# A change to a kernel

A Trainium2 kernel in raw Bass. Each change is traced through the code before it is run; then its result is given, and at the end why.

## The inputs

From the reference program:

~~~python
kernel_name = 'mk_cond_resid_d4_seqx_r4_44df15'
~~~

The reference program's inputs, by name, type and shape:

~~~text
x: float32 [8, 512, 256]
cond_1024: float32 [8, 256]
L0_cond_Wx: float32 [256, 256]
L0_cond_Wh: float32 [256, 256]
L0_cond_b: float32 [256]
L1_cond_Wx: float32 [256, 1024]
L1_cond_Wh: float32 [256, 1024]
L1_cond_b: float32 [1024]
L2_cond_w_q: float32 [256, 256]
L2_cond_b_q: float32 [256]
L2_cond_w_k: float32 [256, 256]
L2_cond_b_k: float32 [256]
L2_cond_w_v: float32 [256, 256]
L2_cond_b_v: float32 [256]
L2_cond_w_o: float32 [256, 256]
L2_cond_b_o: float32 [256]
L2_cond_w_f1: float32 [256, 1024]
L2_cond_b_f1: float32 [1024]
L2_cond_w_f2: float32 [1024, 256]
L2_cond_b_f2: float32 [256]
L2_cond_w_ada: float32 [256, 1536]
L2_cond_b_ada: float32 [1536]
L3_cond_gate_w: float32 [768, 4]
L3_cond_gate_b: float32 [4]
L3_cond_time_w: float32 [256, 8]
L3_cond_time_b: float32 [8]
L3_cond_ew1: float32 [4, 256, 1024]
L3_cond_eb1: float32 [4, 1024]
L3_cond_ew2: float32 [4, 1024, 256]
L3_cond_eb2: float32 [4, 256]
L3_cond_sw1: float32 [256, 1024]
L3_cond_sb1: float32 [1024]
L3_cond_sw2: float32 [1024, 256]
L3_cond_sb2: float32 [256]
~~~

## The kernel

This version passes the check below. Parts that the changes do not touch are left out, as marked.

~~~python
import itertools
import math
from contextlib import ExitStack
import numpy as np
import concourse.bass as bass
from concourse import mybir
fp32 = mybir.dt.float32
fp16 = mybir.dt.float16
bf16 = mybir.dt.bfloat16
u32 = mybir.dt.uint32
ALU = mybir.AluOpType
ACT = mybir.ActivationFunctionType
AX = mybir.AxisListType
P = 128
NB, T, D = 8, 512, 256
KC = D // P
CH = 16
NCH = T // CH
H, HD = 16, 16
FF = 1024
FC = FF // P
E, TOPK = 4, 2
NQ = T // P
# ... lines 24 to 27 left out
TO_HEADS = beta(HD / 2, 0.5) / beta(D / 2, 0.5)
FROM_HEADS = 1.0 / TO_HEADS
# ... lines 30 to 36 stand in the diff
    def at(self, round_, n=None):
        return self.sem, round_ * self.per + (self.per if n is None else n)
# ... lines 39 to 45 left out
class Recurrence:
    LAG = 8
    SLOTS = T + LAG
    SIGNALS = ("FI", "G", "OR", "XX", "X1", "sFI", "tG", "sO", "tR", "tC", "bFI", "bG", "bOR", "fiT", "gT", "rT", "w", "c",
               "oT", "hL", "hR", "x1", "xx", "x2", "x_in_0", "x_in_1", "x_in_2", "ld_wx0", "ld_wh0", "ld_bias", "ld_r",
               "ld_h", "ld_lstm", "zeroed", "opened")
    def __init__(self, nc, ctx, mem):
        sb = lambda n, s, d=fp32: mem.enter_context(nc.sbuf_tensor(n, s, d))
        ps = lambda n, w: mem.enter_context(nc.psum_tensor(n, [P, 512], fp32))[:, 0:w]
        self.XX = [sb(f"XX_{c}", [P, KC, CH * 2 * NB]) for c in range(3)]
        self.x1, self.x2 = ([sb(f"{n}_{par}", [P, KC, CH * NB]) for par in range(2)] for n in ("x1c", "x2c"))
        self.wx, self.wh = sb("wx", [P, KC, 4, D + D // 4]), sb("wh", [P, KC, 4, D + D // 4])
        self.bias = sb("bias", [P, D + D // 4])
# ... lines 59 to 62 left out
        self.sO, self.oT = sb("sO", [P, 64]), sb("oT", [P, KC, 32])
# ... lines 64 to 67 left out
def recurrences(nc, R, F, A, W):
    sem, LAG, SLOTS, PIECES = R.sem, R.LAG, R.SLOTS, T // 4
# ... lines 70 to 86 left out
    with nc.Block() as block:
        @block.tensor
        def _(pe):
# ... lines 90 to 112 left out
            def inputs_of_group(g, bank, cols, seeded, raises=None):
# ... lines 114 to 117 left out
                pe.wait_ge(sem["x1"], q + 1)
# ... lines 119 to 162 left out
        def _(dve):
# ... lines 164 to 172 left out
            for i in range(SLOTS):
                g, s, n = i // 4, i % 4, i - LAG
                at_pair = 2 * NB * (i % 2)
                if lstm(i):
# ... lines 177 to 189 left out
                    dve.transpose(flat(R.oT), R.sO[:, :]).then_inc(sem["oT"], 1)
                    dve.wait_ge(sem["tC"], n + 1)
                    dve.wait_ge(sem["oT"], n + 1)
# ... lines 193 to 199 left out
                if s == 0 and 0 <= q < PIECES:
# ... lines 201 to 205 left out
                    dve.tensor_tensor(by_step(piece_of(R.x1, q)), halves(inputs(4 * q, 4))[:, :, :, 0, :], four_slots(4 * q, 0), ALU.add).then_inc(sem["x1"], 1)
# ... lines 207 to 211 left out
                if s == 3 and g >= FIRST:
# ... lines 213 to 217 left out
                    dve.tensor_tensor(by_step(piece_of(R.x2, q)), by_step(piece_of(R.x1, q)), four_slots(4 * g, 1), ALU.add).then_inc(sem["x2"], 1)
# ... lines 219 to 222 left out
        def _(act):
            act.dma_start(R.wh[:, :, :, R_], A["wh"][:, :, :, R_]).then_inc(sem["ld_wh0"], 16)
            act.dma_start(R.bias[:, :], A["bias"]).then_inc(sem["ld_bias"], 16)
# ... lines 226 to 228 left out
            def bias_of_pair(m):
                if m < PAIRS:
                    act.copy(R.psOR[m % 2], R.bias[:, O_R]).then_inc(sem["bOR"], 1)
            def bias_of_group(g, bank, cols, raises):
                if 0 <= g - FIRST < PIECES:
                    act.copy(bank[g % 2], R.bias[:, cols]).then_inc(sem[raises], 1)
# ... lines 235 to 241 left out
            for i in range(SLOTS):
# ... lines 243 to 263 left out
                else:
                    if lstm(i):
                        act.wait_ge(sem["oT"], n + 1)
# ... lines 267 to 300 left out
        sb = lambda n, s, d=fp32: ctx.enter_context(nc.sbuf_tensor(n, s, d))
# ... lines 302 to 314 left out
        self.I, self.I16 = sb("I", [P, P]), sb("I16", [P, P], fp16)
        self.of["I"] = self.I
        self.vt = sb("vt", [P, NQ, H, 2 * HD])
        self.ones, self.half, self.mhalf = sb("ones_", [P, P]), sb("half", [P, NQ * 4]), sb("mhalf", [P, NQ])
class AttentionInputs:
# ... lines 320 to 325 left out
        sb = lambda n, s: mem.enter_context(nc.sbuf_tensor(n, s, fp32))
# ... lines 327 to 335 left out
        self.st6, self.mv, self.S = sb("st6r", [P, 6]), sb("mvr", [P, 2]), sb("Sr", [P, 16])
# ... lines 337 to 344 left out
    def at(self, name, chunk, n=None):
        return self.sig[name].at(chunk, n)
# ... lines 347 to 459 left out
    def vector_engine(self, dve):
        C = self.vector
        n, m, d, k, nz, small, e, s1 = (self.S[:, i:i + 1] for i in (0, 1, 5, 6, 8, 9, 10, 13))
        def slot(i):
# ... lines 464 to 466 left out
            if i == 12:
                dve.wait_ge(self.mod_ps, 1)
                dve.tensor_tensor(self.mod[:, :], self.psA[0:NB, 0:2 * E], self.timeb[:, :], ALU.add).then_inc(self.mod_made, 1)
                dve.wait_ge(self.mod_made, 1)
                dve.tensor_scalar(self.mod[:, 0:E], self.mod[:, 0:E], 1.0, None, ALU.add).then_inc(self.mod_made, 1)
# ... lines 472 to 528 left out
    def gpsimd_engine(self, pool):
        W, C, S = self.W, self.gpsimd, self.S
        n, m, a, t, y, d, k, rn, nz, rstd, zz = (S[:, i:i + 1] for i in (0, 1, 2, 3, 4, 5, 6, 7, 8, 14, 15))
        half, mhalf = W.half[:, 0:1], W.mhalf[:, 0:1]
# ... lines 533 to 536 left out
        scaled = lambda out, x, c0, c1: link(pool.tensor_scalar(out, x, c0, c1, ALU.mult, ALU.add))
# ... lines 538 to 544 left out
        for c in range(NCH):
# ... lines 546 to 560 left out
            scaled(t, t, 1.0, -1.0)
# ... lines 562 to 565 left out
            scaled(y, t, 1.0 / 15.0, 1.0 / 13.0)
            for odd in (11.0, 9.0, 7.0, 5.0, 3.0, 1.0):
                scaled(y, y, t, 1.0 / odd)
# ... lines 569 to 573 left out
            scaled(t, t, 1.0, 1e-6)
            both(t, t, mhalf, ALU.pow)
# ... lines 576 to 583 left out
class Stage:
    SIGNALS = {
        "ada25_in": 16, "x_in": 16, "qkv_in": 16, "eb_in": 64, "ew1_in_0": 16, "ew1_in_1": 16, "ew2_in_0": 16, "ew2_in_1": 16, "out": 16,
        "splT_ps": 8, "scores": 32, "av": 16, "O_ps": 4, "tT_ps": KC, "wo_ps": 1,
        "zsT_ps": KC, "u_ps": FC, "ff_ps": 1, "utot_ps": 1, "x3T_ps": KC, "logits": 1, "b6_ps": 1, "eup": STEPS, "edown": STEPS,
        "log2": 1, "squares2": 1, "a_sq": 2, "w_sq": 2, "qkv_sq": NQ, "h_sqrt": 1,
        "hi": 2 * NQ, "splT_act": 3, "exps": 32, "tT_lo": 1, "tanh": 2, "xp": 2 * NQ, "zsT_lo": 1, "u": FC, "u_sq": FC, "x3T_lo": 1,
        "l_exp": 1, "hidden": STEPS, "y_act": 2 * NQ,
# ... lines 592 to 599 stand in the diff
        self.nc, self.W, self.modrow, self.gateb = nc, W.of, W.modrow, W.gateb
        self.PS = [mem.enter_context(nc.psum_tensor(f"bank{i}", [P, 2, 512], fp32)) for i in range(4)]
        self.ada25 = sb("ada25", [P, 4, D])
# ... lines 603 to 609 stand in the diff
        self.x1, self.z, self.w = sb("x1", [P, NQ, D]), sb("z", [P, NQ, D]), sb("w_", [P, NQ, D])
        self.zT = sb("zT", [P, KC, T])
        self.big = sb("big", [P, NQ * 3 * D])
        self.qkv = self.big[:, :].rearrange("p (q a h d) -> p q a h d", q=NQ, a=3, h=H)
        self.spl, self.splT = sb("spl", [P, 2, NQ, H, 4, HD], fp16), sb("splT", [P, 2, H // 2, T], fp16)
        self.vt, self.ones, self.half, self.mhalf, self.I16 = W.vt, W.ones, W.half, W.mhalf, W.I16
# ... lines 616 to 619 left out
        self.oT, self.O = halves[0].rearrange("p (g t) -> p g t", g=H // 4), halves[1].rearrange("p (q h d) -> p q h d", q=NQ, h=H)
        self.hsq = self.spl[:, :, :, :, :, :].rearrange("p a q h s d -> p (a q h s d)").bitcast(fp32)
        self.dump, self.dump_dve, self.uss = sb("dump", [P, 8, D]), sb("dump_dve", [P, D]), sb("uss", [P, T])[:, :]
        self.usq = self.splT[:, :, :, :].rearrange("p a h t -> p (a h t)").bitcast(fp32).rearrange("p (m t) -> p m t", m=FC)
        self.acc, self.S = sb("acc", [P, 8, NQ]), sb("S", [P, 25, NQ])
        self.norm2 = Norm(self.S, sb("mv2", [P, NQ, 2]), sb("st62", [P, NQ, 6]), self.acc[:, 0, :])
        self.hs = sb("hs", [P, 4, NQ, 3 * H])
        self.gin, self.gi, self.gr = sb("gin", [P, 3, KC]), sb("gi", [P, 3, KC]), sb("gr", [1, 64])
        self.gidx, self.g6, self.b6 = sb("gidx", [1, 8], u32), sb("g6", [1, 3 * TOPK]), sb("b6", [P, 3 * TOPK])
        self.wm = sb("wm", [P, TOPK, NQ])
        self.sig = {n: Signal(nc, ctx, "s_" + n, per) for n, per in self.SIGNALS.items()}
        self.chain, self.gate_chain = Chain(nc, ctx, "chain"), Chain(nc, ctx, "gate_chain")
    def bank(self, i):
        return self.PS[i // 2][:, i % 2, :]
    def sem(self, name):
        return self.sig[name].sem
    def expert(self, n):
        return (self.W["sw1"], self.W["sw2"], self.W["sb1"]) if n == 0 else (self.ew1[n - 1], self.ew2[n - 1], self.eb1[:, n - 1, :])
    def y_bank(self, q):
        return self.bank(6 + q // 2)[:, (q % 2) * D:(q % 2 + 1) * D]
def rounds():
    return [(b, b < NB, b > 0) for b in range(NB + 1)]
def tensor_round(pe, M, b, front, experts):
    e, bank, W, I = b - 1, M.bank, M.W, M.W["I"]
    at = lambda name, round_, n=None: M.sig[name].at(round_, n)
    def up(i):
        n, m = divmod(i, FC)
# ... lines 647 to 654 stand in the diff
            pe.wait_ge(*at(f"ew1_in_{n - 1}", e))
        for k in range(KC):
            last = pe.matmul(bank(4 + i % 2), M.expert(n)[0][:, k, m * P:(m + 1) * P], M.x3T[:, k, :], start=k == 0, stop=k == KC - 1)
        last.then_inc(M.sem("eup"), 1)
# ... lines 659 to 683 stand in the diff
            for k in range(KC):
                last = pe.transpose(bank(banks[k])[:, q * P:(q + 1) * P], src[:, q, k * P:(k + 1) * P], I[:, :])
                if q == NQ - 1:
                    last.then_inc(M.sem(done), 1)
# ... lines 688 to 692 left out
    def gate_logits(bk):
        pe.wait_ge(*at("gate_in", e))
        for n in range(3):
            for k in range(KC):
                last = pe.matmul(bank(bk)[0:1, 0:E], M.gi[:, n, k:k + 1], W["gate_w"][:, n * KC + k, :], start=(n, k) == (0, 0), stop=(n, k) == (2, KC - 1))
        last.then_inc(M.sem("logits"), 1)
# ... lines 699 to 714 stand in the diff
                    last = pe.transpose(v16[:, j * 512 + q * P:j * 512 + (q + 1) * P], src, M.I16[:, :])
            last.then_inc(M.sem("splT_ps"), 1)
    units = [(g, kc) for g in range(H // 4) for kc in range(NQ)]
    def scores(n):
        g, kc = units[n]
        for pr in range(2):
            if n:
                pe.wait_ge(*at("exps", b, 2 * (n - 1) + pr + 1))
            elif pr == 0:
                pe.wait_ge(*at("splT_dve", b))
                pe.wait_ge(*at("splT_act", b))
# ... lines 726 to 729 left out
    def values(n):
        g, kc = units[n]
        pe.wait_ge(*at("exps", b, 2 * n + 2))
# ... lines 733 to 739 stand in the diff
            last = pe.matmul(bank(4 + g % 2)[32 * j:32 * j + 32, :], M.vt[:, kc, 4 * g + j, :], M.pexp[:, n % 2, j, :],
                             start=kc == 0, stop=kc == NQ - 1, tile_position=(0, 32 * j))
        last.then_inc(M.sem("av"), 1)
    def back(g):
        pe.wait_ge(*at("oT", b, g + 1))
        if g == 1 and experts:
            pe.wait_ge(*at("b6", e))
        if g >= 2:
            pe.wait_ge(*at("O", b, g - 1))
# ... lines 749 to 780 stand in the diff
                back(g - 1)
# ... lines 782 to 793 stand in the diff
            for k in range(KC):
# ... lines 795 to 812 stand in the diff
        def second(m):
# ... lines 814 to 818 left out
        for m in range(FC):
# ... lines 820 to 822 left out
                last = pe.matmul(bank(m % 2), W["wf1"][:, k, m * P:(m + 1) * P], M.zT[:, k, :], start=k == 0, stop=k == KC - 1)
# ... lines 824 to 838 stand in the diff
    f3 = lambda t: t.rearrange("p a b -> p (a b)")
    C, Gc = M.chain, M.gate_chain
    up = lambda ins, name: ins.then_inc(M.sem(name), 1)
    G = lambda i, m=8: M.gr[:, 8 * i:8 * i + m]
# ... lines 843 to 847 left out
    def gate_input():
        for n, (lo, hi) in enumerate(SEGS):
            if n == 0:
                dve.wait_ge(*at("x3T_lo", e))
                dve.wait_ge(*at("x3T_hi", e))
            Gc.link(dve.tensor_reduce(M.gin[:, n, :], M.x3T[:, :, lo:hi], AX.X, ALU.add))
# ... lines 854 to 859 left out
        Gc.link(dve.tensor_scalar(M.gi[:, 0, :], M.gi[:, 0, :], 1.0 / T, None, ALU.mult))
        dve.wait_ge(Gc.sem, Gc.n)
        up(dve.tensor_scalar(M.gi[:, 1:3, :], M.gi[:, 1:3, :], 1.0 / (T - SEG), None, ALU.mult), "gate_in")
    def gate_logits(bk):
        dve.wait_ge(*at("logits", e))
        Gc.link(dve.tensor_tensor(G(0, E), bank(bk)[0:1, 0:E], M.gateb[:, :], ALU.add))
        dve.wait_ge(Gc.sem, Gc.n)
        Gc.link(dve.tensor_tensor(G(0, E), G(0, E), M.modrow[:, e, 0:E], ALU.mult))
        dve.wait_ge(Gc.sem, Gc.n)
        Gc.link(dve.tensor_tensor(G(0, E), G(0, E), M.modrow[:, e, E:2 * E], ALU.add))
        Gc.link(dve.memset(G(2), -1.0))
        dve.wait_ge(Gc.sem, Gc.n)
        up(dve.tensor_reduce(G(1, 1), G(0, E), AX.X, ALU.max, negate=True), "l_max")
    def gate_choice():
        dve.wait_ge(*at("l_exp", e))
        Gc.link(dve.tensor_reduce(G(3, 1), G(2, E), AX.X, ALU.add))
        dve.wait_ge(Gc.sem, Gc.n)
        Gc.link(dve.reciprocal(G(3, 1), G(3, 1)))
        dve.wait_ge(Gc.sem, Gc.n)
        Gc.link(dve.tensor_scalar(G(2, E), G(2, E), G(3, 1), None, ALU.mult))
        dve.wait_ge(Gc.sem, Gc.n)
        Gc.link(dve.max(G(4), G(2)))
        dve.wait_ge(Gc.sem, Gc.n)
        up(dve.max_index(M.gidx[:, :], G(4), G(2)), "idx")
        Gc.link(dve.tensor_reduce(G(5, 1), G(4, TOPK), AX.X, ALU.add))
        dve.wait_ge(Gc.sem, Gc.n)
        Gc.link(dve.tensor_scalar(G(5, 1), G(5, 1), 1e-8, None, ALU.add))
        dve.wait_ge(Gc.sem, Gc.n)
        Gc.link(dve.reciprocal(G(5, 1), G(5, 1)))
        dve.wait_ge(Gc.sem, Gc.n)
        Gc.link(dve.tensor_scalar(G(4, TOPK), G(4, TOPK), G(5, 1), None, ALU.mult))
        dve.wait_ge(*at("idx", e))
        Gc.link(dve.tensor_copy(G(6), M.gidx[:, :]))
        dve.wait_ge(Gc.sem, Gc.n)
        for n, masked in ((0, 2.0), (1, 1.0)):
            Gc.link(dve.scalar_tensor_tensor(M.g6[:, n * TOPK:(n + 1) * TOPK], G(6, TOPK), masked, G(4, TOPK), ALU.not_equal, ALU.mult))
        up(dve.tensor_copy(M.g6[:, 2 * TOPK:3 * TOPK], G(4, TOPK)), "g6")
    def token_weights(bk):
        dve.wait_ge(*at("b6_ps", e))
        up(dve.tensor_copy(M.b6[:, :], bank(bk)[:, 0:3 * TOPK]), "b6")
        dve.wait_ge(*at("b6", e))
        for n in range(3):
            for s in range(TOPK):
                seg, fac = W["segs"][:, n, :], M.b6[:, n * TOPK + s:n * TOPK + s + 1]
                if n == 0:
                    Gc.link(dve.tensor_scalar(M.wm[:, s, :], seg, fac, None, ALU.mult))
                else:
                    Gc.link(dve.scalar_tensor_tensor(M.wm[:, s, :], seg, fac, M.wm[:, s, :], ALU.mult, ALU.add))
            dve.wait_ge(Gc.sem, Gc.n)
    def move_x3():
        if e:
            dve.wait_ge(*at("out", e - 1))
        up(dve.tensor_tensor(M.x3[:, :, :], M.x1[:, :, :], W["sb2"][:, :].unsqueeze(1).to_broadcast([P, NQ, D]), ALU.add), "x3_moved")
    def expert_biases():
        dve.wait_ge(*at("eb_in", e))
        dve.wait_ge(*at("x3_moved", e))
        for q in range(NQ):
            Gc.link(dve.scalar_tensor_tensor(M.x3[:, q, :], M.eb2[0][:, :], M.wm[:, 0, q:q + 1], M.x3[:, q, :], ALU.mult, ALU.add))
# ... lines 918 to 929 stand in the diff
    def moments(N):
# ... lines 931 to 940 left out
    def log_norm(N, batch):
        dve.wait_ge(*at("pow2", batch, 1))
# ... lines 943 to 952 left out
        centred(N, M.x1, z, M.ada25[:, 2, :], (2, 3))
        dve.wait_ge(*at("log2", batch))
# ... lines 955 to 965 left out
    def normalise(N, za, shift, batch):
        dve.wait_ge(*at("pow2", batch, 2))
# ... lines 968 to 971 left out
    def norm_ratio(N, batch):
        dve.wait_ge(*at("pow2", batch, 3))
# ... lines 974 to 987 left out
    def mobius_factors(X2, nth):
        na, ca, t0, n2, th, be, XY, Y2, den, pp, rr, t1 = (S[:, i, :] for i in (8, 9, 10, 11, 12, 13, 14, 15, 16, 17, 18, 19))
        norms = S[:, 23:25, :]
        dve.wait_ge(*at("pow_m", b, nth + 1))
# ... lines 992 to 1001 left out
        dve.wait_ge(*at("tanh", b, nth + 1))
# ... lines 1003 to 1031 left out
    def head_sums(batch, q):
        dve.wait_ge(*at("qkv_sq", batch, q + 1))
        ins = dve.tensor_reduce(hs[:, 0, q, :], M.hsq[:, q * 768:(q + 1) * 768].rearrange("p (h d) -> p h d", d=HD), AX.X, ALU.add)
        up(ins, "hss") if q == NQ - 1 else C.link(ins)
    hf, h4 = hs[:, 1], lambda t: t.rearrange("p q (a h) -> p q a h", h=H)
    def head_totals(batch):
        dve.wait_ge(C.sem, C.n)
        dve.wait_ge(*at("hss", batch))
        up(dve.tensor_reduce(acc[:, 4:7, :].rearrange("p a q -> p q a"), h4(hs[:, 0]), AX.X, ALU.add), "ss_h")
    def head_factors(batch):
        ht, tn, tr = hs[:, 2], S[:, 20:23, :].rearrange("p a q -> p q a"), hs[:, 3, :, 0:3]
        dve.wait_ge(*at("pow_h", batch))
# ... lines 1044 to 1052 left out
        dve.wait_ge(*at("h_sqrt", batch))
# ... lines 1054 to 1062 left out
    def scaled(batch, q):
        dve.wait_ge(*at("head_f", batch))
        for a in (0, 1):
            up(dve.tensor_tensor(M.qkv[:, q, a], M.qkv[:, q, a], h4(hf)[:, q, a, :].unsqueeze(2).to_broadcast([P, H, HD]), ALU.mult), "qk")
    def low_parts(batch, q):
        for a in (0, 1):
            dst = M.spl[:, a, q].rearrange("p h (s t) d -> p h s t d", t=2)
            hi = [dst[:, :, 0, :, :], dst[:, :, :, 0, :]][a]
# ... lines 1071 to 1078 stand in the diff
        up(dve.tensor_copy(M.oT[:, g, :], bank(4 + g % 2)), "oT")
    def o_moved(g):
        dve.wait_ge(*at("O_ps", b, g + 1))
        up(dve.tensor_copy(M.O[:, :, 4 * g:4 * g + 4, :].rearrange("p q h d -> p q (h d)"), bank(6 + g % 2).rearrange("p (q n) -> p q n", q=NQ)), "O")
    of_group = lambda i, g: hs[:, i, :, 4 * g:4 * g + 4]
    def o_squares(g):
        oss, ond = of_group(0, g), of_group(1, g)
        sums, squares = M.O[:, :, 4 * g:4 * g + 4, 0:HD], M.dump_dve[:, :].rearrange("p (q h d) -> p q h d", q=NQ, h=4)
        dve.wait_ge(*at("O", b, g + 1))
# ... lines 1088 to 1092 left out
        C.link(dve.reciprocal(ond, M.O[:, :, 4 * g:4 * g + 4, HD]))
    def o_scaled(g):
        ond, oh, of = (of_group(i, g) for i in (1, 2, 3))
        dve.wait_ge(*at("root_o", b, g + 1))
# ... lines 1097 to 1107 left out
        up(dve.tensor_tensor(z[:, :, 64 * g:64 * g + 64].rearrange("p q (h d) -> p q h d", h=4), M.O[:, :, 4 * g:4 * g + 4, 0:HD],
# ... lines 1109 to 1116 left out
    if b == 0:
        for q in range(NQ):
            head_sums(0, q)
        head_totals(0)
        head_factors(0)
# ... lines 1122 to 1159 stand in the diff
        o_squares(1)
        o_scaled(0)
# ... lines 1162 to 1164 left out
        oT_moved(3)
# ... lines 1166 to 1172 left out
        dve.wait_ge(*at("pow_o", b))
# ... lines 1174 to 1182 left out
        N = M.norm2
        dve.wait_ge(C.sem, C.n)
        statistics(N, M.x1, range(NQ))
        moments(N)
        centred(N, M.x1, z, M.ada25[:, 2, :], (0, 1))
# ... lines 1188 to 1192 left out
            up(dve.tensor_scalar(z[:, q, :], z[:, q, :], N.s1[:, q:q + 1], None, ALU.mult), "zs")
        dve.wait_ge(*at("zsT_ps", b, 2))
# ... lines 1195 to 1216 stand in the diff
        up(dve.tensor_copy(acc[:, 7, :], bank(0)[:, 0:NQ]), "ss_f")
        dve.wait_ge(*at("pow_f", b))
# ... lines 1219 to 1222 left out
        mobius_products((2, 3), W["bf2"], M.ada25[:, 3, :], M.x1, 1)
        mobius_factors(M.norm2.X2, 1)
        mobius_sum(1)
        for q in range(NQ):
# ... lines 1227 to 1232 stand in the diff
    up = lambda ins, name: ins.then_inc(M.sem(name), 1)
    f3 = lambda t: t.rearrange("p a b -> p (a b)")
    def hidden(*chunks):
        if not experts:
            return
# ... lines 1238 to 1255 stand in the diff
            up(ins, raises)
    def heads_squared(batch, q):
        if q == 0:
            act.wait_ge(*at("qkv_in", batch))
        up(act.activation(M.hsq[:, q * 768:(q + 1) * 768], M.qkv[:, q].rearrange("p a h d -> p (a h d)"), ACT.Square), "qkv_sq")
    def head_roots(batch):
        act.wait_ge(*at("hss", batch))
        up(act.activation(f3(hs[:, 2]), f3(hs[:, 0]), ACT.Sqrt), "h_sqrt")
    def high_parts(batch, q):
        for a in (0, 1):
            dst = M.spl[:, a, q].rearrange("p h (s t) d -> p h s t d", t=2)
            hi = [dst[:, :, 0, :, :], dst[:, :, :, 0, :]][a]
            act.wait_ge(*at("qk", batch, 2 * q + a + 1))
            up(act.copy(hi, M.qkv[:, q, a].unsqueeze(2).to_broadcast([P, H, 2, HD])), "hi")
    def mobius_squares(nth, between):
        for q in range(NQ):
            act.wait_ge(*at("a", b, NQ * nth + q + 1))
            squares(z, acc[:, 1, :], 0, q, "a_sq" if q == NQ - 1 else None)
        between()
        for q in range(NQ):
            act.wait_ge(*at("w", b, NQ * nth + q + 1))
            squares(M.w, acc[:, 2, :], 4, q, "w_sq" if q == NQ - 1 else None)
    def mobius_scaled(xa, nth):
        act.wait_ge(*at("pq", b, nth + 1))
        for q in range(NQ):
            up(act.activation(z[:, q, :], xa[:, q, :], ACT.Identity, scale=S[:, 17, q:q + 1]), "xp")
    def tanh(nth):
        act.wait_ge(*at("n2", b, nth + 1))
        up(act.activation(S[:, 12, :], S[:, 11, :], ACT.Tanh), "tanh")
    def logarithm(N, batch):
        act.wait_ge(*at("ratio2", batch))
        up(act.activation(N.t1, N.t0, ACT.Ln), "log2")
    def norm_squares(N, za, batch):
# ... lines 1289 to 1296 stand in the diff
            heads_squared(0, q)
# ... lines 1298 to 1342 stand in the diff
            act.wait_ge(*at("u", b, m + 1))
            up(act.activation(M.usq[:, m, :], M.uT[:, m, :], ACT.Square), "u_sq")
            if b + 1 < NB:
# ... lines 1346 to 1373 stand in the diff
    def power(out, base, exponent, after, name):
        pool.wait_ge(*after)
        pool.tensor_tensor(out, base, exponent, ALU.pow).then_inc(M.sem(name), 1)
    def add_outputs(n):
# ... lines 1378 to 1385 stand in the diff
    def norm_powers(N, batch, which):
        if which == 1:
            power(N.n_, N.X2, root, at("ss2", batch, 1), "pow2")
        elif which == 2:
            power(N.t1, N.t0, M.mhalf[:, :], at("ss2", batch, 2), "pow2")
        else:
            power(N.n_, N.squares, root, at("squares2", batch), "pow2")
    def mobius_power(nth):
        pool.wait_ge(*at("w_sq", b, nth + 1))
        power(S[:, 23:25, :], acc[:, 1:3, :], two_roots, at("a_sq", b, nth + 1), "pow_m")
    def head_values(batch):
        power(S[:, 20:23, :].rearrange("p a q -> p q a"), acc[:, 4:7, :].rearrange("p a q -> p q a"),
              M.half[:, 0:3 * NQ].rearrange("p (q a) -> p q a", a=3), at("ss_h", batch), "pow_h")
        hf4 = M.hs[:, 1].rearrange("p q (a h) -> p q a h", h=H)
        pool.wait_ge(*at("head_f", batch))
        for q in range(NQ):
# ... lines 1402 to 1408 stand in the diff
        power(S[:, 8, :], acc[:, 7, :], root, at("ss_t", b), "pow_o")
# ... lines 1410 to 1423 stand in the diff
    rows = lambda batch, lo, hi: ada_dram[batch:batch + 1, lo * D:hi * D].rearrange("o n -> (o n)").partition_broadcast(P)
    flat = lambda t: t.rearrange("p j d -> p (j d)")
    tokens = lambda dram, batch: dram[:, batch, :].rearrange("(q p) d -> p q d", p=P)
    def load_qkv(batch):
        sp.dma_start(M.big[:, :].rearrange("p (q d) -> p q d", q=NQ), tokens(qkv_dram, batch)).then_inc(M.sem("qkv_in"), 16)
    if b == 0:
        load_qkv(0)
    if b + 1 < NB:
        sp.wait_ge(*at("lo", b))
        sp.wait_ge(*at("vt", b))
        load_qkv(b + 1)
    if front:
# ... lines 1436 to 1438 left out
        if b:
            sp.wait_ge(*at("x_out", b - 1))
        sp.dma_start(M.rows[b % 2][:, :, :], tokens(x_dram, b)).then_inc(M.sem("x_in"), 16)
    if experts:
        sp.wait_ge(*at("idx", e))
        index = [sp.value_load(M.gidx[:, s:s + 1], min_val=0, max_val=E - 1) for s in range(TOPK)]
# ... lines 1445 to 1447 left out
        for s, ei in enumerate(index):
# ... lines 1449 to 1455 stand in the diff
def program(nc, A, out):
    with ExitStack() as ctx:
        dram = lambda n, s: nc.dram_tensor(n, s, fp32, kind="Internal").ap()
        ada_dram, mod_dram = dram("ada_scratch", (NB, 6 * D)), dram("mod_scratch", (NB, 2 * E))
        x_dram, qkv_dram = dram("x_scratch", (T, NB, D + 1)), dram("qkv_scratch", (T, NB, 3 * D))
        W = Weights(nc, ctx, A)
# ... lines 1462 to 1465 left out
        with ExitStack() as mem:
            M = Stage(nc, ctx, mem, W)
            with nc.Block() as block:
                @block.tensor
                def _(pe):
                    for b, front, experts in rounds():
                        tensor_round(pe, M, b, front, experts)
                @block.vector
                def _(dve):
                    for b, front, experts in rounds():
                        vector_round(dve, M, b, front, experts)
                @block.scalar
                def _(act):
                    for b, front, experts in rounds():
                        scalar_round(act, M, b, front, experts)
                @block.gpsimd
                def _(pool):
                    for b, front, experts in rounds():
                        gpsimd_round(pool, M, b, front, experts)
# ... lines 1485 to 1526 left out
~~~

## The check

Each version is built for the chip and then run in the instruction-level simulator with its race detector on. The run must end, and the outputs must be finite and agree with the reference within bounds. A version can fail by a data race, a semaphore race, a deadlock, NaN or inf, wrong values, a read of memory that it has not written, or a refusal by the build. The simulator fills memory that was never written with NaN and refuses most reads of bytes that still belong to an earlier tile.

## Change 1, to the kernel above

~~~diff
--- before.py
+++ after.py
@@ -30,7 +30,8 @@
 SEG = T // 3
 SEGS = [(0, SEG), (SEG, 2 * SEG), (2 * SEG, T)]
 STEPS = (1 + TOPK) * FC
-AFTER_FF, IN_NEXT = FC + 12, STEPS - 2
+LEAD, HIDDEN, IN_NEXT = 3, 5, STEPS - 3
+SPLIT_ACT, SPLIT_DVE = [(0, 0), (0, 2), (1, 0)], [(0, 1), (0, 3), (1, 1), (1, 2), (1, 3)]
 class Signal:
     def __init__(self, nc, ctx, name, per=1):
         self.sem, self.per = ctx.enter_context(nc.semaphore(name)), per
@@ -592,8 +593,8 @@
         "ss2": 2, "hss": 1, "ss_h": 1, "ss_o": 4, "ss_t": 1, "ss_f": 1, "ratio2": 1, "z2": NQ,
         "head_f": 1, "qk": 2 * NQ, "lo": 2 * NQ, "splT_dve": 5, "oT": 4, "O": 4,
         "o_t": 4, "tT_hi": 1, "a": 2 * NQ, "w": 2 * NQ, "n2": 2, "pq": 2, "zs": NQ, "zsT_hi": 1, "u_ss": FC - 1, "x_out": NQ, "x3T_hi": 1,
-        "x3_moved": 1, "gate_in": 1, "l_max": 1, "idx": 1, "g6": 1, "b6": 1, "x3_bias": NQ, "y_dve": NQ,
-        "pow2": 3, "pow_h": 1, "root_o": 4, "pow_o": 1, "pow_f": 1, "pow_m": 2, "vt": NQ, "y": 3 * NQ,
+        "x3_moved": 1, "gate_in": 1, "l_max": 1, "idx": 1, "g6": 1, "b6": 1, "x3_bias": NQ, "x3_out": NQ,
+        "pow2": 3, "pow_h": 1, "root_o": 4, "pow_o": 1, "pow_f": 1, "pow_m": 2, "vt": NQ, "y": 2 * NQ,
     }
     def __init__(self, nc, ctx, mem, W):
         sb = lambda n, s, d=fp32: mem.enter_context(nc.sbuf_tensor(n, s, d))
@@ -603,7 +604,7 @@
         self.ew1, self.ew2 = [sb(f"ew1_{i}", [P, KC, FF]) for i in range(TOPK)], [sb(f"ew2_{i}", [P, FC, D]) for i in range(TOPK)]
         self.x3, self.x3T = sb("x3", [P, NQ, D]), sb("x3T", [P, KC, T])
         self.exp_scratch = sb("exp_scratch", [P, 1])
-        self.hidden, self.weighted = sb("hidden", [P, 3, T]), sb("weighted", [P, NQ, D])
+        self.hidden, self.weighted = sb("hidden", [P, HIDDEN, T]), sb("weighted", [P, NQ, D])
         self.eb2, self.eb1 = [sb(f"eb2_{i}", [P, D]) for i in range(TOPK)], sb("eb1s", [P, TOPK, FC])
         self.rows = [sb(f"x_{par}", [P, NQ, D + 1]) for par in range(2)]
         self.x, self.X2 = [t[:, :, 0:D] for t in self.rows], [t[:, :, D] for t in self.rows]
@@ -647,8 +648,8 @@
         if i == 0:
             pe.wait_ge(*at("x3T_hi", e))
             pe.wait_ge(*at("x3T_lo", e))
-        elif front and i in (FC, FC + 1):
-            pe.wait_ge(*at("oT", b, i - FC + 3))
+        if i < 2 and front:
+            pe.wait_ge(*at("oT", b, i + 3))
         if i >= 2:
             pe.wait_ge(*at("hidden", e, i - 1))
         if n and m == 0:
@@ -659,25 +660,25 @@
     def down(i, e=e):
         n, m = divmod(i, FC)
         pe.wait_ge(*at("hidden", e, i + 1))
-        if i == 0 and e:
-            pe.wait_ge(*at("y_act", e - 1))
-        elif i == FC:
-            pe.wait_ge(*at("O" if front else "y_dve", b if front else e))
-        elif i == 2 * FC:
-            pe.wait_ge(*at("y_act", e, NQ))
+        if i == 0 and front:
+            pe.wait_ge(*at("O", b))
+        elif i == 0:
+            pe.wait_ge(*at("x3_out", e - 1))
+        elif m == 0:
+            pe.wait_ge(*at("y_act", e, n * NQ))
         if n and m == 0:
             pe.wait_ge(*at(f"ew2_in_{n - 1}", e))
         for q in range(NQ):
-            last = pe.matmul(M.y_bank(q), M.hidden[:, i % 3, q * P:(q + 1) * P], M.expert(n)[1][:, m, :],
+            last = pe.matmul(M.y_bank(q), M.hidden[:, i % HIDDEN, q * P:(q + 1) * P], M.expert(n)[1][:, m, :],
                              start=m == 0 and q % 2 == 0, stop=m == FC - 1, skip_group_check=True)
         last.then_inc(M.sem("edown"), 1)
     def steps(lo, hi):
-        if not experts:
-            return
         for i in range(lo, hi):
             up(i)
-            if i - 2 >= (FC if i >= FC else 0):
-                down(i - 2)
+            if i % FC == LEAD + 1:
+                down(i - LEAD - 1)
+            if i >= LEAD and i % FC != LEAD:
+                down(i - LEAD)
     def transposes(src, banks, done, made, round_):
         for q in range(NQ):
             pe.wait_ge(*at(made, round_, q + 1))
@@ -699,16 +700,16 @@
     def gate_factors(bk):
         pe.wait_ge(*at("g6", e))
         pe.matmul(bank(bk)[:, 0:3 * TOPK], M.ones[0:1, :], M.g6[:, :], start=True, stop=True).then_inc(M.sem("b6_ps"), 1)
-    def split_transposes(a):
+    def split_transposes(a, batch):
         for hp2 in range(H // 4):
             v16 = bank(hp2).bitcast(fp16)
-            if a == 0 and b and hp2 in (0, 2):
-                pe.wait_ge(*at("a" if hp2 else "ss_f", b - 1))
+            if a == 0 and batch and hp2 in (0, 2):
+                pe.wait_ge(*at("a" if hp2 else "ss_f", batch - 1))
             for q in range(NQ):
                 if hp2 == 0:
-                    pe.wait_ge(*at("lo", b, 2 * q + a + 1))
+                    pe.wait_ge(*at("lo", batch, 2 * q + a + 1))
                 if q == 0 and a == 1:
-                    pe.wait_ge(*at(*(("splT_act", b, hp2 // 2 + 1) if hp2 in (0, 2) else ("splT_dve", b, hp2 // 2 + 1))))
+                    pe.wait_ge(*at(*(("splT_act", batch, hp2 // 2 + 1) if hp2 in (0, 2) else ("splT_dve", batch, hp2 // 2 + 1))))
                 for j in range(2):
                     hp = 2 * hp2 + j
                     src = M.spl[:, a, q, 2 * hp:2 * hp + 2].rearrange("p h s d -> p (h s d)")
@@ -733,7 +734,8 @@
         if n == 0:
             pe.wait_ge(*at("vt", b))
             if experts:
-                pe.wait_ge(*at("hidden", e, FC))
+                pe.wait_ge(*at("x3T_lo", e))
+                pe.wait_ge(*at("x3T_hi", e))
         if kc == 0 and g >= 2:
             pe.wait_ge(*at("oT", b, g - 1))
         for j in range(4):
@@ -749,32 +751,27 @@
         for q in range(NQ):
             last = pe.transpose(bank(6 + g % 2)[:, q * P:(q + 1) * P], M.oT[:, g, q * P:(q + 1) * P], I[:, :])
         last.then_inc(M.sem("O_ps"), 1)
+    if b == 0:
+        split_transposes(0, 0)
+        split_transposes(1, 0)
+    if experts:
+        if e:
+            pe.wait_ge(*at("hidden", e - 1))
+        transposes(M.x1, (4, 5), "x3T_ps", "x_out", e)
     if front:
-        split_transposes(0)
-    if e >= 1:
-        down(IN_NEXT, e - 1)
-        pe.wait_ge(*at("hidden", e - 1))
-    if experts:
-        transposes(M.x1, (4, 5), "x3T_ps", "x_out", e)
-    if e >= 1:
-        down(IN_NEXT + 1, e - 1)
-    if front:
-        steps(0, 3)
-        split_transposes(1)
-        steps(3, FC)
-        if experts:
-            down(FC - 2)
-            down(FC - 1)
         scores(0)
         for n, (g, kc) in enumerate(units):
+            if e >= 1 and n < STEPS - IN_NEXT:
+                down(IN_NEXT + n, e - 1)
             if n + 1 < len(units):
                 scores(n + 1)
             elif experts:
-                up(FC)
-            if n == 1 and experts:
-                pe.wait_ge(*at("y_dve", e))
+                up(0)
+            if n == 4 and experts:
+                if e:
+                    pe.wait_ge(*at("x3_out", e - 1))
                 gate_logits(7)
-            if n == 7 and experts:
+            if n == 9 and experts:
                 gate_factors(7)
             values(n)
             if kc == 1 and g > 0:
@@ -782,12 +779,13 @@
         output_transposes(0)
         back(H // 4 - 1)
         if experts:
-            up(FC + 1)
-            down(FC)
-            up(FC + 2)
+            up(1)
+            up(2)
+            down(0)
+            up(3)
         output_transposes(1)
         if experts:
-            down(FC + 1)
+            up(4)
         pe.wait_ge(*at("tT_lo", b))
         pe.wait_ge(*at("tT_hi", b))
         for q in range(NQ):
@@ -795,18 +793,22 @@
                 last = pe.matmul(bank(2 + q // 2)[:, (q % 2) * D:(q % 2 + 1) * D], M.zT[:, k, q * P:(q + 1) * P], W["wo"][:, k, :], start=k == 0, stop=k == KC - 1)
         last.then_inc(M.sem("wo_ps"), 1)
         if experts:
-            up(FC + 3)
-        steps(FC + 4, AFTER_FF)
+            down(1)
+            steps(LEAD + 2, FC + LEAD + 2)
+            up(FC + LEAD + 2)
         transposes(M.z, (0, 1), "zsT_ps", "zs", b)
-    elif experts:
+        if experts:
+            down(FC + 2)
+    else:
+        for i in range(IN_NEXT, STEPS):
+            down(i, e - 1)
         steps(0, 2)
         gate_logits(0)
         steps(2, 5)
         gate_factors(0)
-        steps(5, FC)
-        down(FC - 2)
-        down(FC - 1)
-        steps(FC, AFTER_FF)
+        steps(5, STEPS)
+        for i in range(IN_NEXT, STEPS):
+            down(i)
     if front:
         pe.wait_ge(*at("zsT_lo", b))
         pe.wait_ge(*at("zsT_hi", b))
@@ -824,15 +826,25 @@
             last.then_inc(M.sem("u_ps"), 1)
             if m:
                 second(m - 1)
+        if experts:
+            up(FC + LEAD + 3)
         second(FC - 1).then_inc(M.sem("ff_ps"), 1)
+        if experts:
+            down(FC + 3)
         pe.wait_ge(*at("u_ss", b))
         for q in range(NQ):
             last = pe.matmul(bank(0)[:, q:q + 1], M.uss[:, q * P:(q + 1) * P], M.ones[:, 0:1], start=q == 0, stop=True, skip_group_check=True)
         last.then_inc(M.sem("utot_ps"), 1)
-    steps(AFTER_FF, STEPS)
-    if experts and not front:
-        down(IN_NEXT)
-        down(IN_NEXT + 1)
+        if experts:
+            steps(FC + LEAD + 4, STEPS - 3)
+        if b + 1 < NB:
+            split_transposes(0, b + 1)
+        if experts:
+            steps(STEPS - 3, STEPS - 1)
+        if b + 1 < NB:
+            split_transposes(1, b + 1)
+        if experts:
+            steps(STEPS - 1, STEPS)
 def vector_round(dve, M, b, front, experts):
     e, bank, S, acc, hs, W, z = b - 1, M.bank, M.S, M.acc, M.hs, M.W, M.z
     at = lambda name, round_, n=None: M.sig[name].at(round_, n)
@@ -918,12 +930,11 @@
         dve.wait_ge(Gc.sem, Gc.n)
         for q in range(NQ):
             up(dve.scalar_tensor_tensor(M.x3[:, q, :], M.eb2[1][:, :], M.wm[:, 1, q:q + 1], M.x3[:, q, :], ALU.mult, ALU.add), "x3_bias")
-    def shared_outputs():
-        dve.wait_ge(*at("edown", e, FC))
-        if e:
-            dve.wait_ge(*at("y", e - 1))
-        for q in range(NQ):
-            up(dve.tensor_copy(M.weighted[:, q, :], M.y_bank(q)), "y_dve")
+    def last_outputs(e):
+        dve.wait_ge(*at("y", e))
+        dve.wait_ge(*at("edown", e))
+        for q in range(NQ):
+            up(dve.scalar_tensor_tensor(M.x3[:, q, :], M.y_bank(q), M.wm[:, 1, q:q + 1], M.x3[:, q, :], ALU.mult, ALU.add), "x3_out")
     def statistics(N, xa, qs):
         for q in qs:
             C.link(dve.bn_stats(N.st6[:, q, :], xa[:, q, :]))
@@ -1071,8 +1082,8 @@
             lo = [dst[:, :, 1, :, :], dst[:, :, :, 1, :]][a]
             dve.wait_ge(*at("hi", batch, 2 * q + a + 1))
             up(dve.tensor_tensor(lo, M.qkv[:, q, a].unsqueeze(2).to_broadcast([P, H, 2, HD]), hi, ALU.subtract), "lo")
-    def splT_moved(a, hp2):
-        dve.wait_ge(*at("splT_ps", b, 4 * a + hp2 + 1))
+    def splT_moved(batch, a, hp2):
+        dve.wait_ge(*at("splT_ps", batch, 4 * a + hp2 + 1))
         up(dve.tensor_copy(M.splT[:, a, 2 * hp2:2 * hp2 + 2, :].rearrange("p j t -> p (j t)"), bank(hp2).bitcast(fp16)), "splT_dve")
     def oT_moved(g):
         dve.wait_ge(*at("av", b, NQ * (g + 1)))
@@ -1122,38 +1133,33 @@
         for q in range(NQ):
             scaled(0, q)
             low_parts(0, q)
-    if front:
-        splT_moved(0, 1)
+        for a, hp2 in SPLIT_DVE:
+            splT_moved(0, a, hp2)
     if experts:
         dve.wait_ge(*at("x3T_ps", e, 2))
         up(dve.tensor_copy(M.x3T[:, 1, :], bank(5)), "x3T_hi")
-    if front:
-        splT_moved(0, 3)
-    if experts:
         gate_input()
-    if front:
-        for hp2 in (1, 2, 3):
-            splT_moved(1, hp2)
+        if e:
+            last_outputs(e - 1)
     if experts and front:
-        shared_outputs()
         gate_logits(7)
-        move_x3()
-        gate_choice()
     elif experts:
         gate_logits(0)
         gate_choice()
         move_x3()
         token_weights(0)
         expert_biases()
-        shared_outputs()
+        last_outputs(e)
     if front:
         oT_moved(0)
         if experts:
-            token_weights(7)
-        oT_moved(1)
+            gate_choice()
         o_moved(0)
         o_squares(0)
+        oT_moved(1)
         if experts:
+            token_weights(7)
+            move_x3()
             expert_biases()
         oT_moved(2)
         o_moved(1)
@@ -1195,22 +1201,24 @@
         up(dve.tensor_copy(M.zT[:, 1, :], bank(1)), "zsT_hi")
     if front:
         heads = b + 1 < NB
+        if heads:
+            head_sums(b + 1, 0)
+            head_sums(b + 1, 1)
         for m in range(1, FC):
             dve.wait_ge(*at("u_sq", b, m + 1))
             if m > 1:
                 dve.wait_ge(*at("u_ss", b, m - 1))
             up(dve.tensor_tensor(M.uss, M.usq[:, 0, :] if m == 1 else M.uss, M.usq[:, m, :], ALU.add), "u_ss")
-            if heads and m in (1, 2):
-                head_sums(b + 1, 2 * m - 2)
-                head_sums(b + 1, 2 * m - 1)
-                if m == 2:
-                    head_totals(b + 1)
-            if heads and m == 4:
+            if heads and m == 1:
+                head_sums(b + 1, 2)
+                head_sums(b + 1, 3)
+                head_totals(b + 1)
+            if heads and m == 3:
                 head_factors(b + 1)
+            if heads and m >= 4:
+                scaled(b + 1, m - 4)
             if heads and m >= 5:
                 low_parts(b + 1, m - 5)
-            if heads and m >= 4:
-                scaled(b + 1, m - 4)
         if heads:
             low_parts(b + 1, NQ - 1)
         dve.wait_ge(*at("utot_ps", b))
@@ -1227,6 +1235,9 @@
             if q == 0:
                 dve.wait_ge(C.sem, C.n)
             up(dve.tensor_tensor(M.x1[:, q, :], M.x1[:, q, :], M.x[b % 2][:, q, :], ALU.add), "x_out")
+        if heads:
+            for a, hp2 in SPLIT_DVE:
+                splT_moved(b + 1, a, hp2)
 def scalar_round(act, M, b, front, experts):
     e, bank, S, acc, hs, W, z = b - 1, M.bank, M.S, M.acc, M.hs, M.W, M.z
     at = lambda name, round_, n=None: M.sig[name].at(round_, n)
@@ -1238,18 +1249,19 @@
         for i in chunks:
             n, m = divmod(i, FC)
             act.wait_ge(*at("eup", e, i + 1))
-            if i >= 3:
-                act.wait_ge(*at("edown", e, i - 2))
+            if i >= HIDDEN:
+                act.wait_ge(*at("edown", e, i - HIDDEN + 1))
             if i == FC:
                 act.wait_ge(*at("eb_in", e))
             up(act.activation(M.hidden[:, i % 3, :], bank(4 + i % 2), ACT.Gelu_apprx_tanh, bias=M.expert(n)[2][:, m:m + 1]), "hidden")
-    def outputs(n, e=e):
-        if e < 0:
+    def outputs(n):
+        if not experts:
             return
         act.wait_ge(*at("edown", e, (n + 1) * FC))
-        act.wait_ge(*at("y", e, n * NQ))
-        for q in range(NQ):
-            up(act.activation(M.weighted[:, q, :], M.y_bank(q), ACT.Identity, scale=M.wm[:, n - 1, q:q + 1]), "y_act")
+        if n or e:
+            act.wait_ge(*(at("y", e, NQ) if n else at("y", e - 1)))
+        for q in range(NQ):
+            up(act.activation(M.weighted[:, q, :], M.y_bank(q), ACT.Identity, scale=M.wm[:, 0, q:q + 1] if n else 1.0), "y_act")
     def squares(src, sums, where, q, raises=None):
         ins = act.activation(M.dump[:, where + q, :], src[:, q, :], ACT.Square, accum_out=sums[:, q:q + 1])
         if raises:
@@ -1289,8 +1301,8 @@
         for q in range(NQ):
             act.wait_ge(*at("z2", batch, q + 1))
             squares(za, N.squares, 0, q, "squares2" if q == NQ - 1 else None)
-    def splT_moved(a, hp2):
-        act.wait_ge(*at("splT_ps", b, 4 * a + hp2 + 1))
+    def splT_moved(batch, a, hp2):
+        act.wait_ge(*at("splT_ps", batch, 4 * a + hp2 + 1))
         up(act.copy(M.splT[:, a, 2 * hp2:2 * hp2 + 2, :].rearrange("p j t -> p (j t)"), bank(hp2).bitcast(fp16)), "splT_act")
     if b == 0:
         for q in range(NQ):
@@ -1298,45 +1310,40 @@
         head_roots(0)
         for q in range(NQ):
             high_parts(0, q)
+        for a, hp2 in SPLIT_ACT:
+            splT_moved(0, a, hp2)
     if front:
-        splT_moved(0, 0)
-        splT_moved(0, 2)
+        act.activation(M.exp_scratch[:, :], M.mhalf[:, 0:1], ACT.Exp)
     if experts:
         act.wait_ge(*at("x3T_ps", e, 1))
         up(act.copy(M.x3T[:, 0, :], bank(4)), "x3T_lo")
-        outputs(2, e - 1)
     if front:
-        hidden(0, 1, 2)
-        splT_moved(1, 0)
-        hidden(3, 4, 5, 6, 7)
-        act.activation(M.exp_scratch[:, :], M.mhalf[:, 0:1], ACT.Exp)
         for n in range(H // 4 * NQ):
             for pr in range(2):
                 act.wait_ge(*at("scores", b, 2 * n + pr + 1))
                 if n >= 2:
                     act.wait_ge(*at("av", b, n - 1))
                 up(act.activation(M.pexp[:, n % 2, 2 * pr:2 * pr + 2, :], M.PS[pr][:, :, :], ACT.Exp, scale=1.0 / math.sqrt(HD)), "exps")
-            if n == 3 and experts:
+            if n == 6 and experts:
                 act.wait_ge(*at("l_max", e))
                 up(act.activation(M.gr[:, 16:16 + E], M.gr[:, 0:E], ACT.Exp, bias=M.gr[:, 8:9]), "l_exp")
-        hidden(8)
+        hidden(0)
         act.wait_ge(*at("tT_ps", b, 1))
         up(act.copy(M.zT[:, 0, :], bank(0)), "tT_lo")
+        hidden(1, 2, 3, 4)
+        mobius_squares(0, lambda: None)
+        hidden(5, 6)
+        tanh(0)
+        mobius_scaled(M.x[b % 2], 0)
+        hidden(7, 8)
+        logarithm(M.norm2, b)
         hidden(9, 10)
-        mobius_squares(0, lambda: hidden(11))
-        hidden(12)
-        tanh(0)
-        hidden(13)
-        mobius_scaled(M.x[b % 2], 0)
-        hidden(14, 15)
-        logarithm(M.norm2, b)
-        hidden(16)
         norm_squares(M.norm2, z, b)
-        hidden(17)
-        outputs(1)
-        hidden(18, 19)
+        outputs(0)
+        hidden(11, 12)
         act.wait_ge(*at("zsT_ps", b, 1))
         up(act.copy(M.zT[:, 0, :], bank(0)), "zsT_lo")
+        hidden(13)
         for m in range(FC):
             act.wait_ge(*at("u_ps", b, m + 1))
             up(act.activation(M.uT[:, m, :], bank(m % 2), ACT.Identity, bias=W["bf1"][:, m:m + 1]), "u")
@@ -1346,28 +1353,38 @@
                 if m < 2:
                     heads_squared(b + 1, 2 * m)
                     heads_squared(b + 1, 2 * m + 1)
-                if m == 3:
+                if m == 2:
                     head_roots(b + 1)
                     act.activation(M.exp_scratch[:, :], M.mhalf[:, 0:1], ACT.Gelu_apprx_tanh)
                 if m >= 5:
                     high_parts(b + 1, m - 5)
         if b + 1 < NB:
             high_parts(b + 1, NQ - 1)
-        mobius_squares(1, lambda: hidden(20))
-        hidden(21)
+        hidden(14)
+        mobius_squares(1, lambda: hidden(15))
+        hidden(16)
         tanh(1)
-        hidden(22)
+        hidden(17)
         mobius_scaled(M.x1, 1)
+        hidden(18)
+        outputs(1)
+        hidden(19, 20)
+        if b + 1 < NB:
+            splT_moved(b + 1, 0, 0)
+            splT_moved(b + 1, 0, 2)
+        hidden(21, 22)
+        if b + 1 < NB:
+            splT_moved(b + 1, 1, 0)
         hidden(23)
     else:
-        if experts:
-            hidden(0, 1)
-            act.wait_ge(*at("l_max", e))
-            up(act.activation(M.gr[:, 16:16 + E], M.gr[:, 0:E], ACT.Exp, bias=M.gr[:, 8:9]), "l_exp")
-            hidden(*range(2, 18))
-            outputs(1)
-            hidden(*range(18, STEPS))
-            outputs(2)
+        hidden(0, 1)
+        act.wait_ge(*at("l_max", e))
+        up(act.activation(M.gr[:, 16:16 + E], M.gr[:, 0:E], ACT.Exp, bias=M.gr[:, 8:9]), "l_exp")
+        hidden(*range(2, 11))
+        outputs(0)
+        hidden(*range(11, 19))
+        outputs(1)
+        hidden(*range(19, STEPS))
 def gpsimd_round(pool, M, b, front, experts):
     e, S, acc = b - 1, M.S, M.acc
     at = lambda name, round_, n=None: M.sig[name].at(round_, n)
@@ -1378,8 +1395,8 @@
         if not experts:
             return
         for q in range(NQ):
-            pool.wait_ge(*(at("y_act", e, NQ * (n - 1) + q + 1) if n else at("y_dve", e, q + 1)))
-            pool.wait_ge(*(at("y", e, NQ * (n - 1) + q + 1) if n else at("x3_bias", e, q + 1)))
+            pool.wait_ge(*at("y_act", e, NQ * n + q + 1))
+            pool.wait_ge(*(at("y", e, q + 1) if n else at("x3_bias", e, q + 1)))
             pool.tensor_tensor(M.x3[:, q, :], M.x3[:, q, :], M.weighted[:, q, :], ALU.add).then_inc(M.sem("y"), 1)
     root = M.half[:, 0:NQ]
     two_roots = M.half[:, 0:2 * NQ].rearrange("p (a q) -> p a q", a=2)
@@ -1402,7 +1419,6 @@
             pool.tensor_tensor(M.vt[:, q, :, 0:HD], M.qkv[:, q, 2], hf4[:, q, 2, :].unsqueeze(2).to_broadcast([P, H, HD]), ALU.mult).then_inc(M.sem("vt"), 1)
     if b == 0:
         head_values(0)
-    add_outputs(0)
     if front:
         for g in range(H // 4):
             power(M.hs[:, 2, :, 4 * g:4 * g + 4], M.hs[:, 0, :, 4 * g:4 * g + 4], M.half[:, :].rearrange("p (q h) -> p q h", h=4), at("ss_o", b, g + 1), "root_o")
@@ -1410,14 +1426,14 @@
         mobius_power(0)
         norm_powers(M.norm2, b, 1)
         norm_powers(M.norm2, b, 2)
-    add_outputs(1)
+        norm_powers(M.norm2, b, 3)
+    add_outputs(0)
     if front:
-        norm_powers(M.norm2, b, 3)
         if b + 1 < NB:
             head_values(b + 1)
         power(S[:, 8, :], acc[:, 7, :], root, at("ss_f", b), "pow_f")
         mobius_power(1)
-    add_outputs(2)
+    add_outputs(1)
 def sync_round(sp, M, A, b, front, experts, x_dram, qkv_dram, ada_dram, out):
     e = b - 1
     at = lambda name, round_, n=None: M.sig[name].at(round_, n)
@@ -1449,7 +1465,7 @@
             sp.dma_start(M.ew1[s][:, :, :], A["ew1"][bass.ds(ei, 1)].rearrange("o p k n -> p (o k) n")).then_inc(M.sem(f"ew1_in_{s}"), 16)
             sp.dma_start(M.ew2[s][:, :, :], A["ew2"][bass.ds(ei, 1)].rearrange("o p k n -> p (o k) n")).then_inc(M.sem(f"ew2_in_{s}"), 16)
     if experts:
-        sp.wait_ge(*at("y", e))
+        sp.wait_ge(*at("x3_out", e))
         sp.dma_start(out[e].rearrange("(q p) d -> p q d", p=P), M.x3[:, :, :]).then_inc(M.sem("out"), 16)
     if b == NB:
         sp.wait_ge(*at("out", e))
~~~

### Trace

1. Hunks in order.
- Constants: `LEAD, HIDDEN, IN_NEXT = 3, 5, STEPS - 3` (STEPS 24, IN_NEXT 21), plus the lists `SPLIT_ACT` and `SPLIT_DVE`.
- Signals: `y_dve` goes, `x3_out` (4) arrives, `y` drops from 12 to 8.
- `M.hidden` grows from 3 to 5 slots of T.
- PE `up`/`down`: waits on oT, O, x3_out and y_act; the read of hidden becomes `i % HIDDEN`. `steps` runs down three or four behind up.
- PE `split_transposes(a, batch)` moves to the end of the previous round (banks 0-3, splT_ps).
- `values(0)` waits on x3T_lo/hi.
- PE main order: the expert work moves behind the attention.
- DVE: `shared_outputs` becomes `last_outputs` (x3_out); splT moves; gate order; head sums in the FF loop.
- ACT: waits in `hidden`, `outputs(0)`/`outputs(1)`, new order, exp table warm-up.
- Pool: `add_outputs(0)`/`(1)` only, norm_powers 3 moved.
- SP: output waits for x3_out.

2. Split transposes, round 0. ACT moves (0,0),(0,2),(1,0), three against `"splT_act": 3`; DVE moves five against `"splT_dve": 5`. For a=1, PE waits splT_act 1 (bank 0), splT_dve 1 (bank 1), splT_act 2 (bank 2), splT_dve 2 (bank 3). Each follows the copy of the same bank's a=0 contents. The counts match.

3. Split transposes for batch b+1. Bank 0 held the utot result; PE waits `ss_f` of batch-1, raised by the copy from bank 0. Banks 2 and 3 wait for all 8 of `a`. Does splT, which shares bytes with usq, get overwritten too early? DVE's uss sums precede utot, and utot precedes ss_f, so splT_moved comes after the usq reads. Closed by `pe.wait_ge(*at("u_ss", b))`.

4. Head work in the FF loop. `head_sums(b+1, 0)` and `(…,1)` need ACT's m=0 squares; sums 2 and 3 need m=1, and DVE takes them after waiting u_sq 2. `head_factors` at m=3 needs h_sqrt, raised at ACT's m=2, whose own inputs come at DVE's m=1. Pool's head_values follows `add_outputs(0)`, which needs y_act 1..4. ACT raises those in `outputs(0)`, before the FF loop. No cycle appears here.

5. Gate, round b=1 (e=0). PE issues gate_logits at n=4, before values(4). DVE reads the logits before oT_moved(0); back(0) comes at n=5, so its wait on oT 1 can be met. ACT's l_exp follows exps of n=6; `gate_choice` then makes g6, and gate_factors at n=9 precedes back(1) in that same trip, which waits b6. The order holds.

6. `steps` count. Manual PE order with front and experts: up(0), up(1), up(2), down(0), up(3), up(4), down(1), then steps(5, 13). i=5: up(5), down(2). i=6: up(6), down(3). i=10: down(7). i=11: up only. i=12: down(8), down(9). Then up(13), down(10), up(14), down(11), steps(15, …): i=15 gives down(12). i=19 gives up only, i=20 gives down(16) and down(17), i=23 gives down(20); downs 21, 22 and 23 go to the next round. Every step occurs once. down(8) waits y_act 4 and ACT's outputs(0) waits edown 8, met by down(7); hidden(11) comes after outputs(0), and up(12) needs only hidden 11, that is hidden(10). No deadlock.

7. `last_outputs`. From b=2, DVE waits y(e-1)=8 and edown(e-1)=24. PE supplies downs 21..23 at n=0..2, before it waits x3_out at n=4. x3 has its weighted additions finished by the y wait. Order closed.

8. The hidden ring: does the writer use the slots that the reader expects? Reader: `M.hidden[:, i % HIDDEN, q * P:(q + 1) * P]`, modulus 5. Writer, a context line left as it was: `M.hidden[:, i % 3, :]`, modulus 3. Writer slots for i=0..7: 0,1,2,0,1,2,0,1. Reader slots: 0,1,2,3,4,0,1,2. The indices agree for 0, 1 and 2 and differ at 3. The writer never touches slots 3 and 4.

9. The writer's waits: `if i >= HIDDEN: act.wait_ge(*at("edown", e, i - HIDDEN + 1))`. Chunks 3 and 4 therefore wait only for eup 4 and eup 5. Chunk 3 writes slot 0, which down(0) reads. PE issues down(0) before up(3), and the Trainium skill's TensorE page says matmuls complete in program order, so eup 4 implies that down(0) has finished. That pair is ordered.

10. Chunk 4 writes slot 1, which down(1) reads. Does something order down(1) before it? hidden(4) waits eup 5, raised by up(4), and down(1) is issued after up(4) and after the wo matmuls. So eup 5 says nothing of down(1). ACT's line is `hidden(1, 2, 3, 4)` with no edown wait for i=4.

11. The reverse order: does down(1) wait for hidden(4)? `pe.wait_ge(*at("hidden", e, i + 1))` asks for 2. Between up(4) and down(1) PE waits tT_lo, which ACT raises before hidden(1), and tT_hi from DVE, whose visible source is the output transposes. The lines that raise tT_hi are left out, but it is DVE's half of the same move and no printed dependency joins it to hidden(4). up(4) itself waits hidden 4 at most in the form `i - 1` = 3. Nothing orders the write of slot 1 against its read, in round b=1 already.

12. Further pairs. Chunk 5 writes slot 2 after edown 1 and eup 6, while down(2), its reader, follows up(5): unordered as well. Then down(3) reads slot 3, which this stage never writes; those bytes hold NaN or leftovers of the freed recurrence memory, so it would be a bad read or wrong values. On the PE queue it lies two downs behind down(1).

13. Other operands: y_bank as PSUM input of scalar_tensor_tensor, one tensor from PSUM, with M.x3 and the pointer in SBUF, is legal. `scale=1.0` in outputs(0) is an immediate. The ring grows by 4 KiB per partition; the total cannot be formed from the printed lines.

14. Weighing. Round 0 has no experts and meets nothing. In round 1 the first fault is the unordered pair ACT hidden(4) write against PE down(1) read of slot 1; it needs no particular timing to be unordered. The read of the unwritten slot 3 is certain too but comes later, and NaN or wrong values after that. The forecast is a failure by a data race on `M.hidden`, with the unwritten read as the next candidate.

Verdict before the run: it fails with a data race (chance of passing: 2 in 100).

### Result

The version failed with a data race.

~~~text
RaceCondition: Single-core race (core 0)
WRITE(hidden) without proper synchronization with prior op READ(hidden) which is PE instruction #17550, but this WRITE is only synchronized with PE instructions through #17541.
Prior Instruction I-39594 :  PE Matmult wait:S[s_hidden]>=2 out=[dt.float32@bank3_set:[[1024, 128], [1, 256]]] in=[dt.float32@W_sw2_set+256:[[2048, 128], [1, 256]], dt.float32@hidden_set+512:[[2560, 128], [1, 128]]] start_tensor_calc=False stop_tensor_calc=False tile_size=(128, 128) tile_position=(0, 0) 
Current Instruction I-48006 : ACT Activation wait:S[s_eup]>=5 out=[dt.float32@hidden_set+512:[[2560, 128], [1, 512]]] in=[dt.float32@bank2_set:[[1024, 128], [1, 512]], dt.float32@W_sb1_set+4:[[8, 128], [1, 1]], 1, 0] func=ActivationFunctionType.Gelu_apprx_tanh  update:S[s_hidden]++1
~~~

## Trying a fix

Steps 8 to 10 found this. The write at `hidden_set+512` is `hidden(4)`, released by `s_eup` at 5; the PE read there, waiting for `s_hidden` at 2, is `down(1)`. `i % 3` gives slot 1 for chunk 4, while the waits assume `HIDDEN` slots. The writer needs the reader's modulus.

~~~diff
--- before.py
+++ after.py
@@ -1254,5 +1254,5 @@
             if i == FC:
                 act.wait_ge(*at("eb_in", e))
-            up(act.activation(M.hidden[:, i % 3, :], bank(4 + i % 2), ACT.Gelu_apprx_tanh, bias=M.expert(n)[2][:, m:m + 1]), "hidden")
+            up(act.activation(M.hidden[:, i % HIDDEN, :], bank(4 + i % 2), ACT.Gelu_apprx_tanh, bias=M.expert(n)[2][:, m:m + 1]), "hidden")
     def outputs(n):
         if not experts:
~~~

Chunk 4 then writes slot 4, and chunk 5 returns to slot 0 only after `edown` reaches 1, which is `down(0)`. Every later chunk waits in the same way for the reader of its own slot, and all five slots are written before they are read. No count or allocation changes. The remaining risk is a second fault in the large reordering, across rounds or in left-out lines, that the first one hid. Chance of passing: 85 in 100.

The patched version passed the check.

The patched version passed in the simulator, so the race on `hidden` is gone and no other fault showed; it was not run on a chip. The one-line patch cures the fault: writer, reader and reuse wait now share `HIDDEN`. It gives up nothing of the change and adds no wait, and the printed code shows no other place that still indexes the ring by 3.

## Why change 1 failed

The rule comes from the code's waits: a write to a ring slot must be ordered after the slot's last read, and the wait on `edown` at `i - HIDDEN + 1` gives that order by itself only if a slot comes round no sooner than every `HIDDEN` chunks. Before the change both indices used modulus 3 and ACT waited for edown `i - 2`, so chunk 4 waited for `down(1)`. A chip would be harmed: the Trainium skill's overview of the architecture says that engines synchronise only through semaphores, and even with lucky timing `down(3)` reads a slot never written as `hidden` (not run).

The trace in hindsight. Steps 8 to 11 decided it, and the message bears out the pair of steps 10 and 11. One loose wording is in step 11: "up(4) itself waits hidden 4 at most". The wait is `i - 1` = 3, as the same sentence ends, and the argument stands. Step 11 also leaned on left-out lines for tT_hi; the result shows that they do not order this pair. Step 12's further faults, chunk 5 against `down(2)` and the unwritten slot 3, were not reported in the failing run; the patched version has neither, since writer and reader share modulus 5. Its pass also agrees with steps 2 to 7 in the simulator.

To carry over. When a ring's depth changes, check that the writer and the reader pick the same slot for each chunk and that each reuse of a slot is ordered after its last read, by the reuse wait or by another chain such as that of step 9. Run the first few chunks by hand.
